# A change to a kernel

A Trainium2 kernel in Tile. Each change is traced through the code before it is run; then its result is given, and at the end why.

## The inputs

The reference program's inputs, by name, type and shape:

~~~text
x: float32 [8, 128, 128, 128]
L0_conv_conv_w: float32 [64, 128, 3, 3]
L0_conv_bn1_g: float32 [64]
L0_conv_bn1_b: float32 [64]
L0_conv_bn1_m: float32 [64]
L0_conv_bn1_v: float32 [64]
L0_conv_cg1_w: float32 [4, 64, 1, 1]
L0_conv_cg1_b: float32 [4]
L0_conv_cgbn_g: float32 [4]
L0_conv_cgbn_b: float32 [4]
L0_conv_cgbn_m: float32 [4]
L0_conv_cgbn_v: float32 [4]
L0_conv_cg2_w: float32 [64, 4, 1, 1]
L0_conv_cg2_b: float32 [64]
L0_conv_tau: float32 [8, 1, 1]
L1_conv_conv_w: float32 [128, 128, 3, 3]
L1_conv_conv_b: float32 [128]
L1_conv_gn_w: float32 [128]
L1_conv_gn_b: float32 [128]
L1_conv_in_proj_w: float32 [64, 16]
L1_conv_conv1d_w: float32 [32, 1, 4]
L1_conv_conv1d_b: float32 [32]
L1_conv_x_proj_w: float32 [33, 32]
L1_conv_dt_proj_w: float32 [32, 1]
L1_conv_dt_proj_b: float32 [32]
L1_conv_A_log: float32 [32, 16]
L1_conv_D: float32 [32]
L1_conv_out_proj_w: float32 [16, 32]
~~~

## The kernel

This version passes the check below.

~~~python
from contextlib import ExitStack
import numpy as np
import concourse.bass as bass
import concourse.tile as tile
from concourse import mybir
from concourse._compat import with_exitstack
F32 = mybir.dt.float32
AF = mybir.ActivationFunctionType
ALU = mybir.AluOpType
AX = mybir.AxisListType
PSUM = bass.MemoryType.PSUM
DRAM = bass.MemoryType.DRAM
P = 128
C = 128
H = 128
W = 128
HW = H * W
CD = 64
HD = 8
MID = 4
L = 8
G = 16
DI = 32
DS = 16
KC = 4
NG = 4
LP = 4
NH = 2
BN_EPS = 1e-5
GN_EPS = 1e-5
NRM_EPS = 1e-6
KEEP = 1.0e30
NF = W // 2 + 1
def _fields(widths):
    at, out = 0, {}
    for name, n in widths:
        out[name] = (at, n)
        at += n
    return out, at
C0, C0_N = _fields([
    ("ident", P), ("fwd", P), ("cos", P), ("sin", P), ("nsin", P), ("inv", P),
    ("eighth", P), ("mask", P), ("nmask", P),
])
C1, C1_N = _fields([
    ("ident", P), ("spread", LP * P), ("gather", LP * DI), ("taps", KC * L), ("same4", LP),
    ("group", P), ("ends", 2 * DI), ("place", NH * P),
])
W0, W0_N = _fields([
    ("bn1_g", 1), ("bn1_b", 1), ("bn1_m", 1), ("bn1_v", 1), ("tau", 1),
    ("cg1_w", 2 * MID), ("cg1_b", MID), ("cgbn_g", MID), ("cgbn_b", MID), ("cgbn_m", MID),
    ("cgbn_v", MID), ("cg2_w", CD * MID), ("cg2_b", CD), ("conv_w", 9 * CD),
])
W1, W1_N = _fields([
    ("conv_b", 1), ("gn_w", 1), ("gn_b", 1), ("conv1d_b", 1), ("dt_b", 1), ("D", 1), ("xp_dt", 1),
    ("in_w", 2 * DI), ("conv1d_w", KC * DI), ("dt_w", DI), ("xp_b", DS), ("xp_c", DS),
    ("A_log", P), ("out_w", G), ("conv_w", 9 * C),
])
def _constants():
    i = np.arange(P)
    c0 = np.zeros((P, C0_N), np.float64)
    def put(c, fields, name, v):
        at, n = fields[name]
        c[:, at:at + n] = np.asarray(v, np.float64).reshape(P, n)
    ang = 2.0 * np.pi * ((i[:, None] * i[None, :]) % P) / P
    cos, sin = np.cos(ang), np.sin(ang)
    re, im = np.arange(NF), np.arange(1, NF - 1)
    sin[:, [0, NF - 1]] = 0.0
    sin[[0, NF - 1], :] = 0.0
    put(c0, C0, "ident", np.eye(P))
    put(c0, C0, "fwd", np.concatenate([cos[:, re], -sin[:, im]], 1))
    put(c0, C0, "cos", cos)
    put(c0, C0, "sin", sin)
    put(c0, C0, "nsin", -sin)
    twice = np.where((re == 0) | (re == NF - 1), 1.0, 2.0)
    put(c0, C0, "inv", np.concatenate([cos[re] * twice[:, None], 2.0 * sin[im]], 0) / HW)
    head = (i[:, None] // HD == i[None, :] // HD).astype(np.float64)
    put(c0, C0, "eighth", head / HD)
    put(c0, C0, "mask", head)
    put(c0, C0, "nmask", (head - 1.0) * KEEP)
    c1 = np.zeros((P, C1_N), np.float64)
    put(c1, C1, "ident", np.eye(P))
    k, col = i % DI, np.arange(P) % 8
    put(c1, C1, "spread", np.stack([k[:, None] == col[None, :] * LP + l for l in range(LP)], 1))
    put(c1, C1, "gather", np.stack(
        [(i % 8)[:, None] * LP + l == np.arange(DI)[None, :] for l in range(LP)], 1))
    tok = i // G
    put(c1, C1, "taps", np.stack(
        [tok[:, None] - np.arange(L)[None, :] + KC - 1 == k for k in range(KC)], 1))
    put(c1, C1, "same4", (i % LP)[:, None] == np.arange(LP)[None, :])
    item = np.where(i // DI < LP - 1, i // DI, LP)
    put(c1, C1, "ends", np.stack([
        (i % 2 == q)[:, None] & (item[:, None] == np.arange(DI)[None, :] % LP) for q in range(2)], 1))
    put(c1, C1, "place", np.stack([
        (i[:, None] // LP == i[None, :] // LP) & (np.array(to)[i % LP][:, None] == i[None, :] % LP)
        for to in ((0, LP, LP, LP), (LP, LP - 2, LP - 1, LP - 1))], 1))
    put(c1, C1, "group", (i[:, None] // 32 == i[None, :] // 32) / 32.0)
    return c0.astype(np.float32), c1.astype(np.float32)
def _taps(dil):
    t = [(ky, kx) for ky in range(3) for kx in range(3)]
    t.remove((1, 1))
    return [(ky * 3 + kx, (ky - 1) * dil, (kx - 1) * dil) for ky, kx in [(1, 1)] + t]
def _conv_taps(nc, outs, wt, srcs, base, r, dil, k0=0, k1=9):
    taps = _taps(dil)
    for n in range(k0, k1):
        t, dy, dx = taps[n]
        a, b = max(0, -(r + dy)), min(4, H - (r + dy))
        wa, wb = max(0, -dx), min(W, W - dx)
        for out, src in zip(outs, srcs):
            nc.tensor.matmul(
                out[:, a:b, wa:wb], wt[:, t, :],
                src[:, r + dy + a - base:r + dy + b - base, wa + dx:wb + dx],
                start=(n == 0), stop=(n == len(taps) - 1),
            )
@with_exitstack
def layer0(ctx, tc, x, w0, c0, x1):
    nc = tc.nc
    B = x.shape[0]
    const = ctx.enter_context(tc.tile_pool(name="l0_const", bufs=1))
    big = ctx.enter_context(tc.tile_pool(name="l0_big", bufs=1))
    ct = const.tile([P, C0_N], F32, name="l0_ct")
    wt = const.tile([P, W0_N], F32, name="l0_wt")
    nc.scalar.dma_start(wt, w0)
    nc.scalar.dma_start(ct, c0)
    def cf(name):
        at, n = C0[name]
        return ct[:, at:at + n]
    def wf(name):
        at, n = W0[name]
        return wt[:, at:at + n]
    convw = wf("conv_w").rearrange("p (t c) -> p t c", c=CD)
    def bn(g, v, m, beta, extra, n, name):
        s = const.tile([P, n], F32, name=f"{name}_s")
        t = const.tile([P, n], F32, name=f"{name}_t")
        nc.vector.tensor_scalar(s, v, BN_EPS, None, ALU.add)
        nc.scalar.activation(s, s, AF.Sqrt)
        nc.vector.reciprocal(s, s)
        nc.vector.tensor_mul(s, s, g)
        if extra is None:
            nc.vector.tensor_mul(t, m, s)
            nc.vector.tensor_sub(t, beta, t)
        else:
            nc.vector.tensor_sub(t, extra, m)
            nc.vector.tensor_mul(t, t, s)
            nc.vector.tensor_add(t, t, beta)
        return s, t
    bs, bt = bn(wf("bn1_g"), wf("bn1_v"), wf("bn1_m"), wf("bn1_b"), None, 1, "bn1")
    gs, gt = bn(wf("cgbn_g"), wf("cgbn_v"), wf("cgbn_m"), wf("cgbn_b"), wf("cg1_b"), MID, "cgbn")
    w2, b2 = wf("cg2_w"), wf("cg2_b")
    w2r = w2.rearrange("p (c m) -> p c m", m=MID)
    tau_hw = const.tile([P, 1], F32, name="tau_hw")
    nc.vector.tensor_scalar(tau_hw, wf("tau"), float(HW), None, ALU.mult)
    CH = 16
    feat = big.tile([P, H, W], F32, name="feat")
    fT = big.tile([P, P, H], F32, name="fT")
    mT = big.tile([P, H, 2 * MID], F32, name="mT")
    pT = big.tile([P, P], F32, name="pT")
    RW = 6
    NW = H // RW
    RX = RW + 6
    NP = 2 * CD // 4
    START = 3
    def first_rows():
        return [feat[:, H - (2 - b) * RX:H - (1 - b) * RX, :] for b in range(2)]
    def first_load(p):
        for b, xt in enumerate(first_rows()):
            nc.vector.memset(xt[:, 0:3, :], 0.0)
            nc.sync.dma_start(xt[:, 3:RX, :], x[2 * p + b, :, 0:RX - 3, :])
    w_mid = const.tile([P, 2, 3, CD], F32, name="w_mid")
    w_sum = const.tile([P, 3, CD], F32, name="w_sum")
    nc.vector.tensor_add(w_sum, convw[:, 0:3, :], convw[:, 6:9, :])
    nc.vector.tensor_scalar(w_sum, w_sum, 0.5, None, ALU.mult)
    for k, half in ((0, 0.5), (1, -0.5)):
        nc.vector.scalar_tensor_tensor(w_mid[:, k], convw[:, 3:6, :], half, w_sum, ALU.mult, ALU.add)
    w_four = (convw[:, 0:3, :], w_mid[:, 0], w_mid[:, 1], convw[:, 6:9, :])
    w_hid = const.tile([P, 32], F32, name="w_hid")
    nc.vector.memset(w_hid, 0.0)
    nc.vector.tensor_copy(w_hid[:, 0:2 * MID], wf("cg1_w"))
    def convolve(p):
        with tc.tile_pool(name="l0_x", bufs=2) as xp, \
                tc.tile_pool(name="l0_v", bufs=1) as vp, \
                tc.tile_pool(name="l0_t", bufs=2) as tp, \
                tc.tile_pool(name="l0_pc", bufs=1, space=PSUM) as pc, \
                tc.tile_pool(name="l0_pt", bufs=2, space=PSUM) as pt, \
                tc.tile_pool(name="l0_pm", bufs=1, space=PSUM) as pm:
            xins, vs, waiting, rowwise = {}, {}, [], {}
            FOUR = (1, 2, 0, 3)
            def load(g):
                if g == 0:
                    xins[0] = first_rows()
                    return
                lo = g * RW - 3
                n = min(RX, H - lo)
                xins[g] = []
                for b in range(2):
                    xt = xp.tile([P, RX, W], F32, name=f"xin{b}")
                    nc.sync.dma_start(xt[:, :n, :], x[2 * p + b, :, lo:lo + n, :])
                    if g < NW and n < RX:
                        nc.gpsimd.memset(xt[:, n:RX, :], 0.0)
                    xins[g].append(xt)
            def combine(g):
                for j in FOUR:
                    for b in range(2):
                        xt = xins[g][b]
                        v = vs[b, j] = vp.tile([P, 3, W], F32, name=f"v{b}{j}")
                        r0, r1, r2, r3 = (xt[:, 3 * k:3 * k + 3, :] for k in range(4))
                        eng = nc.vector if g == 0 and b == 0 else nc.gpsimd
                        if j == 1:
                            eng.tensor_add(v, r1, r2)
                        else:
                            eng.tensor_sub(v, *{0: (r0, r2), 2: (r2, r1), 3: (r1, r3)}[j])
            def columns_of(kx):
                dx = (kx - 1) * 3
                return max(0, -dx), min(W, W - dx), dx
            def block(g):
                m = {}
                for j in FOUR:
                    m[j] = pc.tile([P, 3, W], F32, name=f"m{j}")
                    for kx in (1, 0, 2):
                        wa, wb, dx = columns_of(kx)
                        for b in range(2):
                            nc.tensor.matmul(
                                m[j][b * CD:(b + 1) * CD, :, wa:wb], w_four[j][:, kx, :],
                                vs[b, j][:, :, wa + dx:wb + dx], start=(kx == 1), stop=(kx == 2))
                r = g * RW
                both = vp.tile([P, 2, 3, W], F32, name="both")
                low = vp.tile([P, 3, W], F32, name="low")
                nc.scalar.copy(low, m[2])
                nc.vector.tensor_add(both[:, 0], m[1], low)
                nc.vector.tensor_sub(both[:, 1], m[1], low)
                nc.vector.tensor_add(feat[:, r:r + 3, :], m[0], both[:, 0])
                nc.vector.tensor_sub(feat[:, r + 3:r + RW, :], both[:, 1], m[3])
                f = feat[:, r:r + RW, :]
                nc.scalar.activation(f, f, AF.Gelu, bias=bt, scale=bs)
            def rest():
                r, xt = NW * RW, xins[NW]
                m = pc.tile([P, 3, W], F32, name="m0")
                for ky in (1, 0):
                    for kx in (1, 0, 2):
                        wa, wb, dx = columns_of(kx)
                        for b in range(2):
                            nc.tensor.matmul(
                                m[b * CD:(b + 1) * CD, 0:H - r, wa:wb], convw[:, ky * 3 + kx, :],
                                xt[b][:, 3 * ky:3 * ky + H - r, wa + dx:wb + dx],
                                start=(ky == 1 and kx == 1), stop=(ky == 0 and kx == 2))
                nc.scalar.activation(feat[:, r:H, :], m[:, 0:H - r, :], AF.Gelu, bias=bt, scale=bs)
            def turn(r):
                tps = pt.tile([P, 4, P], F32, name="tps")
                for j in range(4):
                    nc.tensor.transpose(tps[:, j, :], feat[:, r + j, :], cf("ident"))
                nc.vector.tensor_copy(fT[:, :, r:r + 4], tps.rearrange("p j c -> p c j"))
                rowwise[r] = tp.tile([P, 4, P], F32, name="ft4")
                nc.scalar.copy(rowwise[r], tps)
                hidden_back()
                if r % CH + 4 == CH:
                    hidden_inputs(r + 4 - CH)
            def hidden_inputs(r0):
                mps = pm.tile([P, 4, W], F32, name="mps")
                for q in range(4):
                    nc.tensor.matmul(
                        mps[32 * q:32 * q + 32], w_hid, feat[:, r0 + 4 * q:r0 + 4 * q + 4, :],
                        start=True, stop=True)
                ms = vp.tile([P, 4, W], F32, name="ms")
                nc.scalar.copy(ms, mps)
                waiting.append((r0, ms))
            def hidden_back():
                while waiting:
                    r0, ms = waiting.pop()
                    tps = pt.tile([P, 4, P], F32, name="tps")
                    for j in range(4):
                        nc.tensor.transpose(tps[:, j, :], ms[:, j, :], cf("ident"))
                    nc.vector.tensor_copy(
                        mT[:, r0:r0 + CH, :].rearrange("p (q j) m -> p j q m", j=4),
                        tps.rearrange("p j (q k) -> p j q k", q=4)[:, :, :, 0:2 * MID])
            def products(r):
                f = rowwise.pop(r)
                for j in range(4):
                    nc.tensor.matmul(gram, f[:, j, :], f[:, j, :], start=(r + j == 0), stop=(r + j == H - 1))
            for g in range(3):
                load(g)
            combine(0)
            turned = summed = 0
            for g in range(NW + 2):
                ready = min(H, g * RW)
                if g < NW:
                    block(g)
                elif g == NW:
                    rest()
                if g + 1 < NW:
                    combine(g + 1)
                if g + 3 <= NW:
                    load(g + 3)
                while summed < turned:
                    products(summed)
                    summed += 4
                while turned + 4 <= ready:
                    turn(turned)
                    turned += 4
            hidden_back()
            while summed < turned:
                products(summed)
                summed += 4
    def spectral(p):
        with tc.tile_pool(name="l0_f1", bufs=1) as f1, \
                tc.tile_pool(name="l0_f2", bufs=2) as f2, \
                tc.tile_pool(name="l0_f3", bufs=3) as f3, \
                tc.tile_pool(name="l0_p1", bufs=1, space=PSUM) as p1:
            mid = slice(1, NF - 1)
            hid = f1.tile([P, 2, MID, NF], F32, name="hid")
            gm = f1.tile([P, P], F32, name="gm")
            dg = f1.tile([P, P], F32, name="dg")
            rn = f1.tile([P, 1], F32, name="rn")
            mx = f1.tile([P, 1], F32, name="mx")
            fas, cgs, zs, xgs, mix = {}, {}, {}, {}, {}
            def rows(key, src, j0):
                ps = p1.tile([P, 4, P], F32, name="ps")
                for k in range(4):
                    nc.tensor.matmul(
                        ps[:, k], src[:, j0 + k] if src is fT else src[:, :, j0 + k], cf("fwd"),
                        start=True, stop=True)
                fas[key] = f2.tile([P, 4, P], F32, name="fa")
                nc.scalar.copy(fas[key], ps)
            def columns(key, which):
                a, out = fas.pop(key), []
                for name, of_re, of_im in (("er", "cos", "sin"), ("ei", "nsin", "cos"))[:which]:
                    e = p1.tile([P, 4, NF], F32, name=name)
                    nc.tensor.matmul(
                        e, cf(of_re), a[:, :, 0:NF], start=True, stop=False, skip_group_check=True)
                    nc.tensor.matmul(
                        e[:, :, mid], cf(of_im), a[:, :, NF:P], start=False, stop=True,
                        skip_group_check=True)
                    out.append(e)
                return out
            def hidden(b):
                er, = columns(("m", b), 1)
                for m in range(MID):
                    nc.scalar.activation(
                        hid[:, b, m, :], er[:, m, :], AF.Gelu, bias=gt[:, m:m + 1], scale=gs[:, m:m + 1])
            def place(n):
                return n * 4 // CD, n * 4 % CD
            def gate_begin(n):
                b, c = place(n)
                cgs[n] = f3.tile([P, 4, NF], F32, name="cg")
                for i in range(4):
                    k = (c + i) * MID
                    nc.scalar.activation(
                        cgs[n][:, i, :], hid[:, b, 0, :], AF.Identity, bias=b2[:, c + i:c + i + 1],
                        scale=w2[:, k:k + 1])
            def gate_end(n):
                b, c = place(n)
                eng = nc.vector if n == 0 else nc.gpsimd
                for m in range(1, MID):
                    t = f2.tile([P, 4, NF], F32, name="cgt")
                    eng.tensor_mul(
                        t, hid[:, b, m:m + 1, :].broadcast_to([P, 4, NF]),
                        w2r[:, c:c + 4, m:m + 1].broadcast_to([P, 4, NF]))
                    eng.tensor_add(cgs[n], cgs[n], t)
            def gate_close(n):
                nc.scalar.activation(cgs[n], cgs[n], AF.Sigmoid)
            def gated(n, e):
                er, ei = e
                cg = cgs.pop(n)
                gp = f1.tile([P, 2, 4, P], F32, name="gp")
                nc.vector.tensor_mul(gp[:, 0, :, 0:NF], er, cg)
                nc.vector.tensor_mul(gp[:, 1, :, NF:P], er[:, :, mid], cg[:, :, mid])
                nc.vector.tensor_mul(gp[:, 1, :, 0:NF], ei, cg)
                nc.vector.scalar_tensor_tensor(
                    gp[:, 0, :, NF:P], ei[:, :, mid], -1.0, cg[:, :, mid], ALU.mult, ALU.mult)
                return gp
            def columns_back(n, gp):
                zps = p1.tile([P, 4, P], F32, name="zps")
                for i in range(4):
                    nc.tensor.matmul(zps[:, i, :], gp[:, 0, i, :], cf("cos"), start=True, stop=False)
                    nc.tensor.matmul(zps[:, i, :], gp[:, 1, i, :], cf("nsin"), start=False, stop=True)
                zs[n] = f2.tile([P, 4, P], F32, name="z")
                nc.vector.tensor_copy(zs[n], zps)
            def rows_back(n):
                (b, c), z = place(n), zs.pop(n)
                ops = p1.tile([P, 4, W], F32, name="ops")
                for i in range(4):
                    nc.tensor.matmul(ops[:, i, :], z[:, i, :], cf("inv"), start=True, stop=True)
                og, xg = f2.tile([P, 4, W], F32, name="og"), xgs.pop(n)
                nc.scalar.activation(ops, ops, AF.Abs)
                nc.vector.tensor_add(og, ops, xg)
                nc.sync.dma_start(
                    x1[2 * p + b][CD + c:CD + c + 4, :, :].rearrange("c h w -> h c w"), og)
            def load_gate(n):
                if n < NP:
                    b, c = place(n)
                    xgs[n] = f3.tile([P, 4, W], F32, name="xg")
                    nc.sync.dma_start(
                        xgs[n], x[2 * p + b, CD + c:CD + c + 4, :, :].rearrange("c h w -> h c w"))
            order = [r0 + j for r0 in range(H - CH, -1, -CH) for j in range(0, CH, 4)]
            def load_mixture(r0):
                mix[r0] = f2.tile([P, CH, W], F32, name="xr")
                for b in range(2):
                    nc.sync.dma_start(
                        mix[r0][b * CD:(b + 1) * CD], x[2 * p + b, 0:CD, r0:r0 + CH, :])
            def mixture():
                if not order:
                    return
                r = order.pop(0)
                r0 = r // CH * CH
                pf = p1.tile([P, 2, 4, W], F32, name="pf")
                nc.tensor.matmul(pf[:, 0], pT, feat[:, r:r + 4, :], start=True, stop=True)
                nc.tensor.matmul(pf[:, 1], cf("eighth"), feat[:, r:r + 4, :], start=True, stop=True)
                sq = f2.tile([P, 4, W], F32, name="sq")
                nc.scalar.activation(sq, pf[:, 0], AF.Square)
                nc.scalar.activation(pf[:, 1], pf[:, 1], AF.Square)
                nc.vector.tensor_add(feat[:, r:r + 4, :], pf[:, 1], sq)
                if r + 4 == r0 + CH:
                    done.append(r0)
            done = []
            def roots():
                while done:
                    r0 = done.pop(0)
                    f = feat[:, r0:r0 + CH, :]
                    nc.scalar.activation(f, f, AF.Sqrt)
                    nc.gpsimd.tensor_add(f, f, mix.pop(r0))
                    for b in range(2):
                        nc.sync.dma_start(x1[2 * p + b][0:CD, r0:r0 + CH, :], f[b * CD:(b + 1) * CD])
                    if r0 >= 2 * CH:
                        load_mixture(r0 - 2 * CH)
            def softmax(k):
                if k == 0:
                    nc.vector.tensor_copy(gm, gram)
                    nc.vector.tensor_mul(dg, gm, cf("ident"))
                    nc.vector.tensor_reduce(rn, dg, AX.X, ALU.add)
                    nc.vector.tensor_scalar(rn, rn, float(HW), NRM_EPS, ALU.mult, ALU.add)
                    nc.scalar.activation(rn, rn, AF.Sqrt)
                    nc.vector.reciprocal(rn, rn)
                    nc.vector.tensor_scalar(gm, gm, rn, None, ALU.mult)
                elif k == 1:
                    t = p1.tile([P, 2, 4, W], F32, name="pf")
                    nc.tensor.transpose(t[:, 0, 0, :], gm, cf("ident"))
                    nc.vector.tensor_scalar(gm, t[:, 0, 0, :], rn, tau_hw, ALU.mult, ALU.mult)
                    nc.vector.tensor_mul(gm, gm, cf("mask"))
                    nc.vector.tensor_add(gm, gm, cf("nmask"))
                    nc.vector.tensor_reduce(mx, gm, AX.X, ALU.max)
                    nc.vector.tensor_scalar(gm, gm, mx, None, ALU.subtract)
                    nc.scalar.activation(gm, gm, AF.Exp)
                elif k == 2:
                    nc.vector.tensor_reduce(rn, gm, AX.X, ALU.add)
                    nc.vector.reciprocal(rn, rn)
                    nc.vector.tensor_scalar(gm, gm, rn, None, ALU.mult)
                    t = p1.tile([P, 2, 4, W], F32, name="pf")
                    nc.tensor.transpose(t[:, 0, 0, :], gm, cf("ident"))
                    nc.vector.tensor_copy(pT, t[:, 0, 0, :])
            for n in range(3):
                load_gate(n)
            rows(("m", 0), mT, 0)
            hidden(0)
            rows(("m", 1), mT, MID)
            gate_begin(0)
            rows(0, fT, 0)
            hidden(1)
            gate_end(0)
            gate_close(0)
            load_mixture(H - CH)
            load_mixture(H - 2 * CH)
            for n in range(NP + 1):
                if n < NP:
                    e = columns(n, 2)
                    gp = gated(n, e)
                    for k in (1, 2) if n == 0 else (n + 2,):
                        if k < NP:
                            gate_begin(k)
                            gate_end(k)
                    if n + 1 < NP:
                        b, c = place(n + 1)
                        rows(n + 1, fT, b * CD + c)
                if n > 0:
                    rows_back(n - 1)
                if n == NP:
                    break
                if n >= START:
                    mixture()
                else:
                    softmax(n)
                columns_back(n, gp)
                if n + 1 < NP:
                    gate_close(n + 1)
                if n >= START and n % 2 == 0:
                    mixture()
                roots()
                load_gate(n + 3)
                if n == NP - 5 and 2 * p + 2 < B:
                    first_load(p + 1)
            assert not order
    p_g = ctx.enter_context(tc.tile_pool(name="l0_pg", bufs=1, space=PSUM))
    gram = p_g.tile([P, P], F32, name="gram")
    E = mybir.EngineType
    with tc.manual_schedule(engines={E.PE, E.Activation, E.DVE, E.Pool, E.SP}):
        first_load(0)
        for p in range(B // 2):
            convolve(p)
            spectral(p)
@with_exitstack
def layer1(ctx, tc, x1, w1, c1, out):
    nc = tc.nc
    B = len(x1)
    const = ctx.enter_context(tc.tile_pool(name="l1_const", bufs=1))
    dram = ctx.enter_context(tc.tile_pool(name="l1_dram", bufs=2, space=DRAM))
    ct = const.tile([P, C1_N], F32, name="l1_ct")
    wt = const.tile([P, W1_N], F32, name="l1_wt")
    nc.scalar.dma_start(wt, w1)
    nc.scalar.dma_start(ct, c1)
    def cf(name):
        at, n = C1[name]
        return ct[:, at:at + n]
    def wf(name):
        at, n = W1[name]
        return wt[:, at:at + n]
    convw = wf("conv_w").rearrange("p (t c) -> p t c", c=C)
    same4 = cf("same4")
    gather = cf("gather").rearrange("p (l d) -> p l d", d=DI)
    ends = cf("ends").rearrange("p (q d) -> p q d", d=DI)
    place = cf("place").rearrange("p (h c) -> p h c", c=P)
    m_u = cf("spread").rearrange("p (l c) -> p l c", c=P)
    m_x = const.tile([P, NH, DI, LP], F32, name="m_x")
    m_z = const.tile([P, NH, DI, LP], F32, name="m_z")
    m_dt = const.tile([P, DI, LP], F32, name="m_dt")
    m_o = const.tile([P, NH, LP, G], F32, name="m_o")
    m_bc = const.tile([P, 2, LP, DS], F32, name="m_bc")
    m_d = const.tile([P, P], F32, name="m_d")
    m_a = const.tile([P, LP, P], F32, name="m_a")
    a_exp = const.tile([P, P], F32, name="a_exp")
    in_x, in_z = wf("in_w")[:, 0:DI], wf("in_w")[:, DI:2 * DI]
    taps = cf("taps").rearrange("p (k l) -> p k l", l=L)
    w_k = wf("conv1d_w").rearrange("p (k d) -> p k d", d=DI)
    with tc.tile_pool(name="l1_prep", bufs=2) as prep:
        for k in range(KC):
            wk = prep.tile([P, DI], F32, name="wk")
            nc.vector.tensor_mul(wk, w_k[:, k, :], in_x)
            for l in range(L):
                tap = taps[:, k, l:l + 1]
                mx = m_x[:, l // LP, :, l % LP]
                if k == 0:
                    nc.vector.tensor_scalar(mx, wk, tap, None, ALU.mult)
                else:
                    nc.vector.scalar_tensor_tensor(mx, wk, tap, mx, ALU.mult, ALU.add)
        for l in range(L):
            nc.vector.tensor_scalar(
                m_z[:, l // LP, :, l % LP], in_z, taps[:, KC - 1, l:l + 1], None, ALU.mult)
        for l in range(LP):
            nc.vector.tensor_scalar(
                m_dt[:, :, l], wf("dt_w"), wf("xp_dt"), same4[:, l:l + 1], ALU.mult, ALU.mult)
            nc.vector.tensor_scalar(m_bc[:, 0, l, :], wf("xp_b"), same4[:, l:l + 1], None, ALU.mult)
            nc.vector.tensor_scalar(m_bc[:, 1, l, :], wf("xp_c"), same4[:, l:l + 1], None, ALU.mult)
        for hf in range(NH):
            for l in range(LP):
                nc.vector.tensor_scalar(m_o[:, hf, l, :], wf("out_w"), same4[:, l:l + 1], None, ALU.mult)
        nc.vector.tensor_scalar(m_d, cf("ident"), wf("D"), None, ALU.mult)
        nc.scalar.activation(a_exp, wf("A_log"), AF.Exp)
        for l in range(LP):
            nc.vector.scalar_tensor_tensor(m_a[:, l, :], a_exp, -1.0, m_u[:, l, :], ALU.mult, ALU.mult)
    m_xh = m_x.rearrange("p f d l -> p f (d l)")
    m_zh = m_z.rearrange("p f d l -> p f (d l)")
    m_dtf = m_dt.rearrange("p d l -> p (d l)")
    m_bcf = m_bc.rearrange("p b l n -> p b (l n)")
    m_of = m_o.rearrange("p f l g -> p f (l g)")
    CH = 8
    RB = 4
    N = RB * C
    GP = 2
    wk1 = ctx.enter_context(tc.tile_pool(name="l1_w1", bufs=1))
    wk2 = ctx.enter_context(tc.tile_pool(name="l1_w2", bufs=2))
    wk3 = ctx.enter_context(tc.tile_pool(name="l1_w3", bufs=3))
    hp = ctx.enter_context(tc.tile_pool(name="l1_h", bufs=9))
    hcp = ctx.enter_context(tc.tile_pool(name="l1_hc", bufs=9))
    p_s = ctx.enter_context(tc.tile_pool(name="l1_ps", bufs=1, space=PSUM))
    p_m = ctx.enter_context(tc.tile_pool(name="l1_pm", bufs=1, space=PSUM))
    p_y = ctx.enter_context(tc.tile_pool(name="l1_py", bufs=1, space=PSUM))
    blocks = [(b, r) for b in range(B) for r in range(0, H, RB)]
    nb = len(blocks)
    taps9 = _taps(1)
    ROWS = {("bb", 0): (0, 4), ("bb", 1): (4, 6), ("cc", 0): (1, 4), ("cc", 1): (4, 8)}
    st8 = {i: {} for i in range(-1, nb)}
    xins, stats, gns, tails = {}, {}, {}, []
    LAST = (3, 6)
    BY_POOL = (4, 5)
    def tiles_of(wide):
        return [slice(0, P)] if wide else [slice(q * DI, (q + 1) * DI) for q in range(P // DI)]
    def live(i):
        return 0 <= i < nb
    def misc():
        return p_m.tile([P, RB, W], F32, name="pm")
    def flat(t):
        return t.rearrange("p a b -> p (a b)")
    def pair(slot):
        return p_s.tile([P, GP, N], F32, name=f"s{slot}")
    def load(i):
        b, r = blocks[i]
        if r % CH == 0:
            lo, hi = max(0, r - 1), min(H, r + CH + 1)
            xin = wk2.tile([P, CH + 2, W], F32, name="xin")
            nc.sync.dma_start(xin[:, :hi - lo, :], x1[b][:, lo:hi, :])
            xins[b, r // CH] = xin, lo
        st8[i]["xin"] = xins[b, r // CH]
    def conv(i, k, wide):
        d = st8[i]
        if k == 0:
            d["pm"] = misc()
        (xin, lo), r = d["xin"], blocks[i][1]
        t, dy, dx = taps9[k]
        a, b = max(0, -(r + dy)), min(RB, H - (r + dy))
        wa, wb = max(0, -dx), min(W, W - dx)
        for c in tiles_of(wide):
            nc.tensor.matmul(
                d["pm"][c, a:b, wa:wb], convw[:, t, c], xin[:, r + dy + a - lo:r + dy + b - lo, wa + dx:wb + dx],
                start=(k == 0), stop=(k == len(taps9) - 1), skip_group_check=True)
    def biased(i):
        d = st8[i]
        d["y"] = wk1.tile([P, RB, W], F32, name="y")
        nc.scalar.activation(d["y"], d["pm"], AF.Identity, bias=wf("conv_b"))
    def turn(i):
        d = st8[i]
        d["pm"] = misc()
        for j in range(RB):
            nc.tensor.transpose(d["pm"][:, j, :], d["y"][:, j, :], cf("ident"))
    def turned(i):
        d = st8[i]
        d["yT"] = wk1.tile([P, N], F32, name="yT")
        nc.scalar.copy(d["yT"], flat(d["pm"]))
    def project_x(i, slot, wide):
        d = st8[i]
        d["ps"] = pair(slot)
        for hf in range(NH):
            for c in tiles_of(wide):
                nc.tensor.matmul(d["ps"][c, hf], m_xh[:, hf, c], d["yT"], start=True, stop=True)
    def silu_x(i):
        d = st8[i]
        d["xc"] = wk3.tile([P, NH, N], F32, name="xc")
        nc.scalar.activation(d["xc"], d["ps"], AF.Silu, bias=wf("conv1d_b"))
    def project_z(i, slot):
        d = st8[i]
        d["pz"] = pair(slot)
        for hf in range(NH):
            k = slice(hf * P // 2, (hf + 1) * P // 2)
            nc.tensor.matmul(d["pz"][:, hf], m_zh[k, hf, :], d["yT"][k], start=True, stop=True)
    def silu_z(i):
        d = st8[i]
        d["zs"] = wk3.tile([P, NH, N], F32, name="zs")
        nc.scalar.activation(d["zs"], d["pz"], AF.Silu)
    def project_dt(i, hf, wide):
        d = st8[i]
        d["pm"] = misc()
        for c in tiles_of(wide):
            nc.tensor.matmul(flat(d["pm"])[c], m_dtf[:, c], d["xc"][:, hf, :], start=True, stop=True)
    def softplus(i, hf):
        d = st8[i]
        d["dt", hf] = wk2.tile([P, N], F32, name=f"dt{hf}")
        nc.scalar.activation(d["dt", hf], flat(d["pm"]), AF.Softplus, bias=wf("dt_b"))
    def inputs(i, hf):
        d = st8[i]
        d["u", hf] = wk1.tile([P, N], F32, name=f"u{hf}")
        nc.gpsimd.tensor_mul(d["u", hf], d["dt", hf], d["xc"][:, hf, :])
    def project_bc(i, k):
        d = st8[i]
        d["pm"] = misc()
        for q in range(4):
            a = q % 2 * DI
            nc.tensor.matmul(
                flat(d["pm"])[q * DI:(q + 1) * DI], m_bcf[:, k, a:a + DI], d["xc"][:, q // 2, :],
                start=True, stop=True)
    def states(i, k):
        d, name = st8[i], "bc"[k]
        d[name] = (wk1, wk2)[k].tile([P, N], F32, name=f"all_{name}")
        nc.scalar.copy(d[name], flat(d["pm"]))
    def lay_states(i, hf, k):
        d, name = st8[i], ("bb", "cc")[k]
        t0, t1 = ROWS[name, hf]
        v = wk1.tile([P, t1 - t0, N], F32, name=f"{name}{hf}")
        for t in range(t0, t1):
            nc.sync.dma_start(
                v[:, t - t0, :], d["bc"[k]][t * DS:(t + 1) * DS, :].unsqueeze(1).broadcast_to([DS, 8, N]))
        d[name, hf] = v
    def store_inputs(i, t):
        d = st8[i]
        d["uw", t] = dram.tile([NG, 8, N], F32, name=f"uw{t}")
        u = d["u", t // LP].rearrange("(d l) n -> l d n", l=LP)
        nc.sync.dma_start(d["uw", t].rearrange("g k n -> (g k) n"), u[t % LP])
    def lay_inputs(i, t):
        d = st8[i]
        v = wk1.tile([P, NG, N], F32, name="ud")
        for g in range(NG):
            if t * GP + g // GP in BY_POOL:
                nc.sync.dma_start(v[:, g, :], d["uw", t][g].unsqueeze(0).broadcast_to([DS, 8, N]))
        d["ud", t] = v
    def spread(i, s, slot, m, name, src):
        d, t, k = st8[i], s // GP, s % GP
        d[name, s] = pair(slot)
        for q in range(GP):
            a = (k * GP + q) * DI
            nc.tensor.matmul(
                d[name, s][:, q], m[a:a + DI, t % LP, :], d[src, t // LP][a:a + DI, :], start=True, stop=True)
    def spread_a(i, s, slot):
        spread(i, s, slot, m_a, "da", "dt")
    def spread_u(i, s, slot):
        spread(i, s, slot, m_u, "ups", "u")
    def exps(i, s):
        da = st8[i]["da", s]
        nc.scalar.activation(da, da, AF.Exp)
    def state_row(i, name, t):
        k = t - ROWS[name, t // LP][0]
        return st8[i][name, t // LP][:, k:k + 1, :].broadcast_to([P, GP, N])
    def inject(i, s):
        d, t = st8[i], s // GP
        h = d["h", s] = hp.tile([P, GP, N], F32, name="h")
        if s in BY_POOL:
            k = s % GP * GP
            nc.gpsimd.tensor_mul(h, d["ud", t][:, k:k + GP, :], state_row(i, "bb", t))
        else:
            nc.vector.tensor_mul(h, d["ups", s], state_row(i, "bb", t))
    def decay(i, s):
        d = st8[i]
        da = d["da", s]
        if s >= GP * (L - 1):
            nc.vector.tensor_mul(d["hc", s], da, d["hc", s])
        elif s >= GP * (L - 2):
            h = d["h", s] = hp.tile([P, GP, N], F32, name="h")
            nc.vector.tensor_mul(h, da, d["h", s - GP])
        else:
            nc.vector.tensor_mul(da, da, d["h", s - GP])
    def add(i, s):
        d = st8[i]
        h = d["h", s]
        nc.vector.tensor_add(h, d["da", s], h)
    def weigh(i, s):
        d, t = st8[i], s // GP
        hc = d["hc", s] = hcp.tile([P, GP, N], F32, name="hc")
        nc.gpsimd.tensor_mul(hc, d["h", s if t < L - 1 else s - GP], state_row(i, "cc", t))
    def cross(i, s):
        d = st8[i]
        cr = d["cr", s] = hcp.tile([P, GP, N], F32, name="hc")
        nc.vector.tensor_mul(cr, d["da", s], d["cbx"].broadcast_to([P, GP, N]))
    def lay_ends(i):
        d = st8[i]
        d["bcs"] = wk1.tile([P, 2, N // 2], F32, name="bcs")
        if i < 0:
            nc.vector.memset(d["bcs"], 0.0)
            return
        for k in range(2):
            src = d["bc"[k]].rearrange("p (q c) -> p q c", c=N // 2)
            t = (L - 2, L - 1)[k]
            nc.sync.dma_start(d["bcs"][DI:3 * DI, k, :], src[(L - 2) * DS:L * DS])
            nc.sync.dma_start(d["bcs"][3 * DI:4 * DI, k, :], src[t * DS:(t + 1) * DS])
    def lay_first(i):
        d, nx = st8[i], st8[min(i + 1, nb - 1)]
        for k in range(2):
            src = nx["bc"[k]].rearrange("p (q c) -> p q c", c=N // 2)
            nc.sync.dma_start(d["bcs"][0:DI, k, :], src[0:DS])
    def lay_own(i):
        d = st8[i]
        d["us"] = wk1.tile([P, N], F32, name="us")
        if i < 0:
            nc.vector.memset(d["us"], 0.0)
            return
        us = d["us"].rearrange("(d j) n -> j d n", j=LP)
        u = d["u", 1].rearrange("(d l) n -> l d n", l=LP)
        for j, l in ((1, LP - 2), (2, LP - 1), (3, LP - 2)):
            nc.sync.dma_start(us[j], u[l])
    def lay_own_first(i):
        d, nx = st8[i], st8[min(i + 1, nb - 1)]
        us = d["us"].rearrange("(d j) n -> j d n", j=LP)
        u = nx["u", 0].rearrange("(d l) n -> l d n", l=LP)
        nc.sync.dma_start(us[0], u[0])
    def end_products(i):
        d = st8[i]
        d["cb"] = wk1.tile([P, N // 2], F32, name="cb")
        nc.gpsimd.tensor_mul(d["cb"], d["bcs"][:, 0, :], d["bcs"][:, 1, :])
    def lay_cross(i):
        d = st8[i]
        d["cbx"] = wk1.tile([P, 1, N], F32, name="cbx")
        cb = d["cb"].rearrange("(i n q) c -> i q n c", n=DS, q=2)[3]
        for q in range(2):
            nc.sync.dma_start(
                d["cbx"][:, 0, q * (N // 2):(q + 1) * (N // 2)],
                cb[q].unsqueeze(1).broadcast_to([DS, 8, N // 2]))
    def ends_sum(i):
        d = st8[i]
        pm = d["pm"] = misc()
        for g in range(NG if i >= 0 else 0):
            nc.tensor.matmul(
                flat(pm)[g * DI:(g + 1) * DI], gather[:, LP - 1, :], d["cr", GP * (L - 1) + g // GP][:, g % GP],
                start=True, stop=False, skip_group_check=True)
        for q in range(2):
            for g in range(NG):
                nc.tensor.matmul(
                    flat(pm)[g * DI:(g + 1) * DI, q * (N // 2):(q + 1) * (N // 2)], ends[:, q, :], d["cb"],
                    start=i < 0, stop=True, skip_group_check=True)
    def own_terms(i):
        d = st8[i]
        d["own"] = wk2.tile([P, N], F32, name="own")
        nc.vector.tensor_mul(d["own"], flat(d["pm"]), d["us"])
    def own_add(i, hf):
        d = st8[i]
        own = st8[i - 1 + hf]["own"]
        for g in range(NG):
            a = slice(g * DI, (g + 1) * DI)
            nc.tensor.matmul(d["yps"][a], place[:, hf, a], own, start=False, stop=False, skip_group_check=True)
    def skip(i, hf):
        d = st8[i]
        d["yps"] = p_y.tile([P, N], F32, name="yps")
        if i == 0 and hf == 0:
            nc.tensor.matmul(d["yps"], m_d, d["xc"][:, hf, :], start=True, stop=False, skip_group_check=True)
        else:
            nc.scalar.mul(d["yps"], d["xc"][:, hf, :], wf("D"))
    def collect(i, t):
        d = st8[i]
        for g in range(NG):
            nc.tensor.matmul(
                d["yps"][g * DI:(g + 1) * DI], gather[:, t % LP, :], d["hc", GP * t + g // GP][:, g % GP],
                start=False, stop=t in LAST, skip_group_check=True)
    def gated(i, hf):
        d = st8[i]
        d["ym", hf] = wk1.tile([P, N], F32, name=f"ym{hf}")
        nc.vector.tensor_mul(d["ym", hf], d["yps"], d["zs"][:, hf, :])
    def project_out(i, k):
        d = st8[i]
        if k == 0:
            d["pm"] = misc()
        for n in range(k * RB, (k + 1) * RB):
            j, hf = n // NH, n % NH
            nc.tensor.matmul(
                d["pm"][:, j, hf * (W // 2):(hf + 1) * (W // 2)], d["ym", hf][:, j * C:(j + 1) * C], m_of[:, hf, :],
                start=True, stop=True)
    def result(i):
        d, (b, r) = st8[i], blocks[i]
        if r == 0:
            gns[b] = dram.tile([C, H, W], F32, name="gn")
            stats[b] = wk2.tile([P, 2, H // RB], F32, name="st")
        d["xr"] = wk1.tile([P, RB, W], F32, name="xr")
        nc.scalar.activation(d["xr"], d["pm"], AF.Identity, accum_out=stats[b][:, 0, r // RB:r // RB + 1])
    def spread_of(i):
        d, (b, r) = st8[i], blocks[i]
        away = wk2.tile([P, 1], F32, name="away")
        sq = wk1.tile([P, RB, W], F32, name="sq")
        k = slice(r // RB, r // RB + 1)
        nc.scalar.mul(away, stats[b][:, 0, k], -1.0 / N)
        nc.scalar.activation(sq, d["xr"], AF.Square, bias=away, accum_out=stats[b][:, 1, k])
    def keep(i):
        d, (b, r) = st8[i], blocks[i]
        nc.sync.dma_start(gns[b][:, r:r + RB, :], d["xr"])
    def norm_of(b):
        mv = wk2.tile([P, 2], F32, name="mv")
        gmv = wk2.tile([P, 2], F32, name="gmv")
        dv = wk2.tile([P, 1], F32, name="dv")
        sc = wk2.tile([P, 1], F32, name="sc")
        bi = wk2.tile([P, 1], F32, name="bi")
        nr = H // RB
        st, dm = stats[b], wk1.tile([P, nr], F32, name="dm")
        nc.vector.tensor_reduce(mv[:, 0:1], st[:, 0], AX.X, ALU.add)
        nc.vector.tensor_scalar(mv[:, 0:1], mv[:, 0:1], 1.0 / HW, None, ALU.mult)
        nc.vector.tensor_scalar(dm, st[:, 0], 1.0 / N, mv[:, 0:1], ALU.mult, ALU.subtract)
        nc.vector.tensor_mul(dm, dm, dm)
        nc.vector.scalar_tensor_tensor(dm, dm, float(N), st[:, 1], ALU.mult, ALU.add)
        nc.vector.tensor_reduce(mv[:, 1:2], dm, AX.X, ALU.add)
        nc.vector.tensor_scalar(mv[:, 1:2], mv[:, 1:2], 1.0 / HW, None, ALU.mult)
        ps = misc().rearrange("p a b -> p (a b)")
        nc.tensor.matmul(ps[:, 0:2], cf("group"), mv, start=True, stop=True)
        nc.vector.tensor_copy(gmv, ps[:, 0:2])
        nc.vector.tensor_sub(dv, mv[:, 0:1], gmv[:, 0:1])
        nc.vector.tensor_mul(dv, dv, dv)
        ps = misc().rearrange("p a b -> p (a b)")
        nc.tensor.matmul(ps[:, 0:1], cf("group"), dv, start=True, stop=True)
        nc.vector.tensor_scalar(sc, ps[:, 0:1], gmv[:, 1:2], GN_EPS, ALU.add, ALU.add)
        nc.scalar.activation(sc, sc, AF.Sqrt)
        nc.vector.reciprocal(sc, sc)
        nc.vector.tensor_mul(sc, sc, wf("gn_w"))
        nc.vector.tensor_mul(bi, gmv[:, 0:1], sc)
        nc.vector.tensor_sub(bi, wf("gn_b"), bi)
        tails.extend((b, r, sc, bi) for r in range(0, H, RB))
    def norm(i):
        b, r = blocks[i]
        if r + RB == H and b + 1 < B:
            norm_of(b)
    loaded, active, summed = [], [], []
    def last_load(i):
        if tails:
            b, r, sc, bi = tails.pop(0)
            v = wk2.tile([P, RB, W], F32, name="v")
            res = wk2.tile([P, RB, W], F32, name="res")
            nc.sync.dma_start(v, gns[b][:, r:r + RB, :])
            nc.sync.dma_start(res, x1[b][:, r:r + RB, :])
            loaded.append((b, r, sc, bi, v, res))
    def last_act(i):
        if loaded:
            b, r, sc, bi, v, res = loaded.pop(0)
            nc.scalar.activation(v, v, AF.Silu, bias=bi, scale=sc)
            active.append((b, r, v, res))
    def last_sum(i):
        if active:
            b, r, v, res = active.pop(0)
            nc.gpsimd.tensor_add(res, res, v)
            summed.append((b, r, res))
    def last_store(i):
        if summed:
            b, r, res = summed.pop(0)
            nc.sync.dma_start(out[b, :, r:r + RB, :], res)
    FIRST = (lay_ends, lay_first, lay_own, lay_own_first, end_products, ends_sum, own_terms)
    ORDER = (
        (load, 4), (store_inputs, 0, 2), (last_store, -2), (exps, -1, 10), (lay_first, -1), (end_products, -1),
        (exps, -1, 13), (lay_own, -1), (add, -1, 11), (conv, 2, 0, 0), (project_z, 1, 0), (silu_z, 1),
        (decay, -1, 10), (decay, -1, 13), (conv, 2, 1, 0), (add, -1, 10), (weigh, -1, 8), (spread_u, 0, 2, 2),
        (spread_a, -1, 15, 1), (gated, -1, 0), (inject, 0, 2), (spread_a, -1, 12, 0), (conv, 2, 2, 0),
        (exps, -1, 15), (lay_cross, -1), (weigh, -1, 15), (lay_inputs, 0, 2), (weigh, -1, 13), (weigh, -1, 10),
        (project_x, 1, 2, 0), (exps, -1, 12), (lay_states, 0, 1, 0), (silu_x, 1), (decay, -1, 15),
        (decay, -1, 12), (cross, -1, 15), (conv, 2, 3, 0), (spread_u, 0, 1, 0), (spread_a, 0, 2, 1),
        (spread_u, 0, 7, 2), (exps, 0, 2), (inject, 0, 1), (conv, 2, 4, 0), (skip, -1, 1), (spread_u, 0, 3, 0),
        (inputs, 0, 1), (inject, 0, 7), (spread_a, -1, 14, 2), (exps, -1, 14), (conv, 2, 5, 0),
        (collect, -1, 4), (decay, 0, 2), (inject, 0, 3), (conv, 2, 6, 0), (weigh, -1, 14), (add, 0, 2),
        (spread_a, 0, 3, 0), (lay_states, 0, 0, 1), (spread_u, 0, 8, 1), (cross, -1, 14), (conv, 2, 7, 0),
        (last_act, -1), (lay_ends, 0), (weigh, -1, 11), (decay, -1, 14), (collect, -1, 5), (inject, 0, 8),
        (weigh, -1, 12), (exps, 0, 3), (decay, 0, 3), (conv, 2, 8, 0), (keep, -2), (spread_u, 0, 9, 1),
        (spread_a, 0, 4, 2), (lay_own_first, -1), (add, 0, 3), (biased, 2), (inject, 0, 4), (norm, -3),
        (turn, 2), (exps, 0, 4), (inject, 0, 9), (decay, 0, 4), (last_load, 0), (turned, 2),
        (spread_a, 0, 6, 0), (exps, 0, 6), (spread_of, -2), (ends_sum, -1), (weigh, 0, 2), (spread_a, 0, 5, 1),
        (add, 0, 4), (own_terms, -1), (exps, 0, 5), (inject, 0, 5), (decay, 0, 6), (spread_u, 0, 6, 2),
        (project_dt, 1, 0, 0), (inject, 0, 6), (decay, 0, 5), (collect, -1, 7), (spread_a, 0, 7, 2),
        (collect, -1, 6), (softplus, 1, 0), (exps, 0, 7), (project_bc, 1, 0), (weigh, 0, 3), (own_add, -1, 1),
        (lay_states, 0, 1, 1), (inputs, 1, 0), (states, 1, 0), (add, 0, 6), (last_sum, -1), (weigh, 0, 4),
        (add, 0, 5), (decay, 0, 7), (gated, -1, 1), (spread_u, 0, 11, 1), (spread_a, 0, 8, 0), (skip, 0, 0),
        (add, 0, 7), (project_bc, 1, 1), (weigh, 0, 5), (exps, 0, 8), (inject, 0, 11), (collect, 0, 1),
        (decay, 0, 8), (spread_u, 0, 10, 2), (lay_states, 1, 0, 0), (states, 1, 1), (weigh, 0, 7),
        (spread_a, 0, 9, 1), (inject, 0, 10), (add, 0, 8), (project_dt, 1, 1, 0), (own_add, 0, 0),
        (exps, 0, 9), (decay, 0, 9), (collect, 0, 2), (spread_a, 0, 11, 0), (softplus, 1, 1), (add, 0, 9),
        (spread_u, 1, 0, 2), (project_out, -1, 0), (inject, 1, 0), (weigh, 0, 6), (project_out, -1, 1),
        (exps, 0, 11), (result, -1), (spread_a, 0, 10, 1), (decay, 0, 11), (spread_a, 0, 13, 2), (weigh, 0, 9),
        (collect, 0, 3),
    )
    TR = 2 * RB
    ends_of = [(nb // (H // RB) - 1, r) for r in range(0, H, TR)]
    held = {}
    def tail_load(k):
        if k < len(ends_of):
            b, r = ends_of[k]
            v = hp.tile([P, TR, W], F32, name="h")
            res = hcp.tile([P, TR, W], F32, name="hc")
            nc.sync.dma_start(v, gns[b][:, r:r + TR, :])
            nc.sync.dma_start(res, x1[b][:, r:r + TR, :])
            held[k] = v, res
    def tail(k, sc, bi):
        (b, r), (v, res) = ends_of[k], held.pop(k)
        nc.scalar.activation(v, v, AF.Silu, bias=bi, scale=sc)
        nc.vector.tensor_add(res, res, v)
        nc.sync.dma_start(out[b, :, r:r + TR, :], res)
    AHEAD = 6
    E = mybir.EngineType
    with tc.manual_schedule(engines={E.PE, E.Activation, E.DVE, E.Pool, E.SP}):
        for i in range(-4, nb + 3):
            for f, ahead, *k in ORDER:
                if live(i + ahead) or i + ahead == -1 and f in FIRST:
                    f(i + ahead, *k)
        i = nb
        while tails or loaded or active or summed:
            last_load(i)
            last_act(i)
            last_sum(i)
            last_store(i)
        assert not tails
        for k in range(AHEAD):
            tail_load(k)
        b = ends_of[0][0]
        norm_of(b)
        _, _, sc, bi = tails[0]
        for k in range(len(ends_of)):
            tail(k, sc, bi)
            tail_load(k + AHEAD)
def network(tc, x, w0, w1, c0, c1, out):
    B = x.shape[0]
    with tc.tile_pool(name="dram", bufs=1, space=DRAM) as dram:
        x1 = [dram.tile([C, H, W], F32, name=f"x1_{b}") for b in range(B)]
        layer0(tc, x, w0, c0, x1)
        layer1(tc, x1, w1, c1, out)
def _laid_out(a):
    def rows(v, n):
        return np.tile(np.asarray(v).reshape(1, -1), (n, 1))
    def column(v):
        return np.tile(np.asarray(v).reshape(-1), P // np.asarray(v).size).reshape(P, 1)
    def spread(v):
        return np.repeat(np.asarray(v).reshape(-1), LP).reshape(P, 1)
    def taps(v):
        v = np.asarray(v)
        return v.transpose(1, 2, 3, 0).reshape(v.shape[1], -1)
    def packed(fields, n, parts):
        w = np.zeros((P, n), np.float32)
        for name, v in parts.items():
            at, k = fields[name]
            w[:, at:at + k] = v.reshape(P, k)
        return w
    q = {k[len("L0_conv_"):]: np.asarray(v) for k, v in a.items() if k.startswith("L0_conv_")}
    cg1 = np.zeros((2, CD, 2, MID), np.float32)
    for b in range(2):
        cg1[b, :, b, :] = q["cg1_w"].reshape(MID, CD).T
    parts = {k: column(q[k]) for k in ("bn1_g", "bn1_b", "bn1_m", "bn1_v")}
    parts |= {k: rows(q[k], P) for k in ("cg1_b", "cgbn_g", "cgbn_b", "cgbn_m", "cgbn_v", "cg2_w", "cg2_b")}
    parts |= {
        "tau": column(np.repeat(q["tau"].reshape(-1), HD)),
        "cg1_w": cg1,
        "conv_w": taps(q["conv_w"]),
    }
    w0 = packed(W0, W0_N, parts)
    q = {k[len("L1_conv_"):]: np.asarray(v) for k, v in a.items() if k.startswith("L1_conv_")}
    xp = q["x_proj_w"]
    parts = {k: column(q[k]) for k in ("conv_b", "gn_w", "gn_b")}
    parts |= {
        "conv1d_b": spread(q["conv1d_b"]),
        "D": spread(q["D"]),
        "dt_b": spread(q["dt_proj_b"]),
        "xp_dt": spread(xp[0]),
        "in_w": np.tile(q["in_proj_w"].T, (L, 1)),
        "conv1d_w": rows(q["conv1d_w"].reshape(DI, KC).T, P),
        "dt_w": rows(q["dt_proj_w"], P),
        "xp_b": np.repeat(xp[1:1 + DS].T, LP, axis=0),
        "xp_c": np.repeat(xp[1 + DS:1 + 2 * DS].T, LP, axis=0),
        "A_log": np.repeat(q["A_log"].reshape(NG, DI // NG, DS).transpose(0, 2, 1).reshape(NG, P), DI, axis=0),
        "out_w": np.repeat(q["out_proj_w"].T, LP, axis=0),
        "conv_w": taps(q["conv_w"]),
    }
    w1 = packed(W1, W1_N, parts)
    return w0, w1
def kernel(**inputs):
    import concourse.bacc as bacc
    from concourse.bass_utils import run_bass_kernel_spmd
    c0, c1 = _constants()
    w0, w1 = _laid_out(inputs)
    arrays = {"x": np.ascontiguousarray(inputs["x"]), "w0": w0, "w1": w1, "c0": c0, "c1": c1}
    nc = bacc.Bacc("TRN2", target_bir_lowering=False, num_devices=1)
    args = [nc.dram_tensor(n, a.shape, F32, kind="ExternalInput").ap() for n, a in arrays.items()]
    out = nc.dram_tensor("out", arrays["x"].shape, F32, kind="ExternalOutput").ap()
    with tile.TileContext(nc) as tc:
        network(tc, *args, out)
    r = run_bass_kernel_spmd(nc, [arrays], core_ids=[0])
    return r.results[0]["out"]
~~~

## The check

Each version is built for the chip and then run in the instruction-level simulator with its race detector on. The run must end, and the outputs must be finite and agree with the reference within bounds. A version can fail by a data race, a semaphore race, a deadlock, NaN or inf, wrong values, a read of memory that it has not written, or a refusal by the build. The simulator fills memory that was never written with NaN and refuses most reads of bytes that still belong to an earlier tile. Tile gives a tile its slot at its first write; tiles of one tag take their slots in the order in which the code first writes them, while other ready work may be reordered; a deadlock over slots is found when the kernel is built.

## Change 1, to the kernel above

~~~diff
--- before.py
+++ after.py
@@ -944,13 +944,27 @@
         nc.scalar.activation(v, v, AF.Silu, bias=bi, scale=sc)
         nc.vector.tensor_add(res, res, v)
         nc.sync.dma_start(out[b, :, r:r + TR, :], res)
-    AHEAD = 6
+    AHEAD = 9
+    TAKES = (inject, decay, weigh, cross)
+    last_i = nb - 1 - min(ahead for f, ahead, *_ in ORDER if f in TAKES)
+    last_at = max(at for at, (f, ahead, *_) in enumerate(ORDER) if f in TAKES and last_i + ahead == nb - 1)
+    MORE = 4
     E = mybir.EngineType
     with tc.manual_schedule(engines={E.PE, E.Activation, E.DVE, E.Pool, E.SP}):
         for i in range(-4, nb + 3):
-            for f, ahead, *k in ORDER:
+            more = nb - MORE <= i < nb
+            for at, (f, ahead, *k) in enumerate(ORDER):
                 if live(i + ahead) or i + ahead == -1 and f in FIRST:
                     f(i + ahead, *k)
+                if (i, at) == (last_i, last_at):
+                    for k in range(AHEAD):
+                        tail_load(k)
+            if more:
+                while loaded or active or summed:
+                    last_act(i)
+                    last_sum(i)
+                    last_store(i)
+                last_load(i)
         i = nb
         while tails or loaded or active or summed:
             last_load(i)
@@ -958,8 +972,6 @@
             last_sum(i)
             last_store(i)
         assert not tails
-        for k in range(AHEAD):
-            tail_load(k)
         b = ends_of[0][0]
         norm_of(b)
         _, _, sc, bi = tails[0]
~~~

### Trace

1. Hunks in order.
- `AHEAD = 6` becomes 9: number of `tail_load` calls ahead of the tails; tags `h` (pool `hp`, bufs=9) and `hc` (pool `hcp`, bufs=9).
- `TAKES`, `last_i`, `last_at`, `MORE`: build-time Python only.
- The ORDER loop gains `enumerate`, and at one point issues nine `tail_load(k)`: SP DMAs from `gns`, `x1` into `h`, `hc`.
- After each of four passes, a drain of `last_act`/`last_sum`/`last_store` and one more `last_load`: tags `v`, `res` (bufs=2).
- The old AHEAD loop after the last pass is removed.

2. Where do the early loads fall? Among TAKES, `ahead` is -1, 0 or 1; the minimum is -1, so `last_i = nb`, which `range(-4, nb + 3)` visits. Entries with ahead -1 run from `(decay, -1, 10)` to `(weigh, -1, 14)`, `(cross, -1, 14)`, `(weigh, -1, 11)`, `(decay, -1, 14)`, and finally `(weigh, -1, 12)`. So `last_at` is `(weigh, -1, 12)` at pass nb, after which no `h` or `hc` is taken for block nb-1. Passes nb+1 and nb+2 make none: TAKES at ahead -1 would name block nb, which is not live.

The inner `for k in range(AHEAD)` overwrites `k`, but only after `f(i + ahead, *k)` has run, and the next loop trip rebinds it. That name is harmless.

3. Are the rows of `gns` written before they are read? There are 32 blocks per batch. `ends_of` has 16 entries of TR=8 rows in batch B-1. Loads k=0..8 read rows 0..71, blocks 0..17 of that batch, that is up to block nb-15. `keep` at ahead -2 has by pass nb-1 written through nb-3, before these loads in program order, and Tile orders the DRAM tile's reads behind its writes. Load k=9 (rows 72..79) comes after `tail(0)`, when `keep` of nb-1 at pass nb+1 has been issued. The last, k=15, rows 120..127, likewise. `x1` was complete before. No unwritten row is read.

4. Is there a slot cycle on `h`? Readers of `h` for block nb-1 are `decay`, `add` and `weigh`; their last in ORDER is `(weigh, -1, 12)` itself. `collect` reads `hc`, not `h`. So all nine `h` slots become free through work issued before the loads.

5. Is there a slot cycle on `hc`? This is the harder case, since readers come later in program order than the loads. At that point `hc` 12, 13, 14, 15 and `cr` 14, 15 are still to be read: six tiles. The ones for t=4 and t=5 have their `collect` already issued, before `(weigh, -1, 12)`. So three `hc` slots are free without later work, and the SP queue stops at about the fourth `res` load until PE runs `ends_sum(-1)`, `collect(-1,7)`, `collect(-1,6)`.

SP entries behind that stall in pass nb: `keep(-2)` and `lay_own_first(-1)`. Does any of the three PE steps need either one?

6. PE after the loads, in order: `ends_sum(-1)`, `collect(-1,7)`, `collect(-1,6)`, `own_add(-1,1)`.
- `ends_sum` reads `cr` (from `cross`, whose `cbx` came by `lay_cross`, earlier) and `cb` (from `end_products`, earlier). Its `misc()` slot was last held by block nb-2's output, read by `result` at the end of pass nb-1. That `result` writes `xr`, whose former tile nb-3 was stored by `keep` in pass nb-1, ahead of the stall. `norm(-3)` names block nb-3, not the end of a batch, so it takes no `misc`.
- `collect` 7 reads `hc` 14, 15, finished by `decay(-1,14)` and `(-1,15)` on DVE, before the loads. `collect` 6 reads 12, 13 from Pool `weigh`. `yps` was begun by `skip(-1,1)`, earlier.
- `own_terms` on DVE does need `us` from `lay_own_first`, but the only PE step that reads `own` is `own_add`, after both collects.

So PE releases all six `hc` tiles without anything from SP behind the loads. Then SP goes on to `keep`, `lay_own_first`; then `own_terms`, `own_add`, `gated`, `project_out`, `result` follow. ACT's `result` of nb-1 waits for `keep` of nb-2, which is then issued. No cycle forms.

7. Does AHEAD=9 overfill during the tails? Nine loads hold nine `h` and nine `hc`. `tail(0)` activates `v`, adds into `res`, stores; then `tail_load(9)` takes the `h` freed by the add and the `hc` freed by the store, both issued before it. Trip 6 loads k=15; trips 7..15 load nothing by `if k < len(ends_of)`. `held` has each k once. Tile shapes: [P,8,128] against `h` [P,2,512], 1024 fp32 each; tag size does not grow.

8. The drain. Batch B-2's `norm_of` runs at pass nb-30 (block nb-33), adding 32 entries; `last_load` comes later in ORDER, so loads 1..27 are done by pass nb-4. After ORDER at nb-4: `loaded=[27]`, `summed=[26]`. Drain: act 27, sum 27, store 26; second turn store 27. Then load 28. Pass nb-3: act 28, load 29, sum 28; drain: act 29, sum 29, stores 28 and 29; load 30. Pass nb-2: loads 31 and 32 likewise. Pass nb-1: act 32, sum 32, store; `tails` is empty, so the extra `last_load` does nothing. No entry is dropped or repeated.

Slots: at load 28 every earlier `v` and `res` has its last reader issued; at load 29 only 28 is live. Never more than two of either, so bufs=2 suffices. Before nb-4, the flow is unaltered.

9. Can the drain stall its engines in a ring? SP's store 27 waits Pool's add, which waits ACT's Silu, which waits load 27. Each is earlier in program order than its waiter, and slots wait only on earlier accessors. ACT and Pool entries ahead of them likewise need nothing from the later SP work. It costs time only.

10. Final loop and statistics. `while tails or loaded or active or summed` finds nothing; `assert not tails` holds; then `norm_of(b)` fills `tails` with the last batch and `tails[0]` gives its `sc`, `bi`. Statistics need all `result`/`spread_of` passes; these ended at pass nb+1. `sc`, `bi` of batch B-2 were last used by act 32. Values are as before.

11. Operands: only DMAs among DRAM and SBUF, ACT Silu on SBUF, Pool add of SBUF tiles; Pool touches no PSUM, which the Trainium skill's PSUM page forbids. The DMA page says DMAs on one queue do not order each other's data; here the `keep`-to-`tail_load` order comes from Tile's completion waits over the tracked DRAM tile, not from SP queue position.

12. Weighing: the riskiest new access is the `res` load into `hc` at pass nb, stalling SP in front of `lay_own_first`; ORDER's placing of `(collect, -1, 7)` and `(collect, -1, 6)` before `(own_add, -1, 1)` closes it. Rows read early are through block nb-15, kept long before. The remaining doubt is a slot rule of the builder not printed here. The forecast is a pass.

Verdict before the run: it passes the check (chance of passing: 86 in 100).

### Result

The version passed the check. It also gave the right result on a Trainium2 chip.

## Why change 1 passed

A near version deadlocked:

~~~text
DeadlockException: Deadlock detected!
Tile res_112796 (needed by I-112798, InstDMACopy from kernel.py::884) is waiting for a slot of tag 'res' (without tag= or offset=, a tile's tag is its name) of pool 'l1_w2' (bufs=2); all of that tag's slots are held by res_112224, res_112609.
Tile s0_112889 (needed by I-112890, InstMatmult from kernel.py::694) is waiting for a slot of tag 's0' (without tag= or offset=, a tile's tag is its name) of pool 'l1_ps' (bufs=1); all of that tag's slots are held by s0_112843.
If the tiles on a line above must be live at the same time, raise bufs= for their tag or give some of them another tag.
  line 1043, in kernel: with tile.TileContext(nc) as tc:
~~~

From that version to this one:

~~~diff
--- before.py
+++ after.py
@@ -954,6 +954,4 @@
         for i in range(-4, nb + 3):
             more = nb - MORE <= i < nb
-            if more:
-                last_load(i)
             for at, (f, ahead, *k) in enumerate(ORDER):
                 if live(i + ahead) or i + ahead == -1 and f in FIRST:
@@ -963,7 +961,9 @@
                         tail_load(k)
             if more:
-                last_act(i)
-                last_sum(i)
-                last_store(i)
+                while loaded or active or summed:
+                    last_act(i)
+                    last_sum(i)
+                    last_store(i)
+                last_load(i)
         i = nb
         while tails or loaded or active or summed:
~~~

The easiest place to break is tag `res` of pool `l1_w2`, `bufs=2`: an extra load must not come before the store that frees its slot. In steady state `(last_store, -2)` stands early in ORDER and `(last_load, 0)` past its middle, after `(last_act, -1)` and before `(last_sum, -1)`, so each pass ends with one summed tile still unstored and one loaded tile.

The near version put `last_load(i)` ahead of ORDER. At the start of pass nb-4, counting loads from 1, tiles 25 (in `summed`) and 26 (in `loaded`) hold both slots. Load 27 asks for a third, and the store of 25 is issued only afterwards, on the same `nc.sync` queue, whose order `manual_schedule` lists as fixed. The message says this: `res_112796` waits and two `res` tiles hold the slots. That these are 27, 25 and 26 is likely; the ids alone do not say it. The `s0` line is likely a consequence of the stopped SP queue.

Here `while loaded or active or summed:` issues every store first, and `last_load(i)` follows. The next pass then acts on that tile before ORDER loads a second, so at most two live. The deciding rule, slots against program order, comes from the code and the message.

The trace in hindsight. Step 8 decided it: recounted, 27 loads are issued by pass nb-4, then 28; 29 and 30; 31 and 32, with at most two `res` live. Step 9 adds that stores wait only on earlier entries.

Step 12 ranked the `hc` load at pass nb as riskiest, whereas the near run broke on `res`, which steps 8 and 9 had closed. Steps 5 and 6 recount too: six `hc` held, three free, and both collects stand before `(own_add, -1, 1)`.

The pass settles the SP stall doubt and the unprinted slot rule for this version. The right chip result is separate evidence. The near version gave no program.

To carry over. When a change adds prefetches to a fixed-order queue, count the tag's live tiles at each added load, and check that the stores freeing its slot are issued before it, not behind it on the same queue.
